# A change to a kernel

A Trainium2 kernel in Tile for eight cores. Each change is traced through the code before it is run; then its result is given, and at the end why.

## The inputs

From the reference program:

~~~python
kernel_name = 'mk_macaron_d1_jaxref_r4_72aa84'
~~~

The reference program's inputs, by name, type and shape, before any split over the cores:

~~~text
L0_attn_x: bfloat16 [8, 512, 512]
L0_attn_W_q: bfloat16 [512, 512]
L0_attn_W_k: bfloat16 [512, 128]
L0_attn_W_v: bfloat16 [512, 128]
L0_attn_W_o: bfloat16 [512, 512]
L0_ffn_w_gate: bfloat16 [512, 2048]
L0_ffn_w_up: bfloat16 [512, 2048]
L0_ffn_w_down: bfloat16 [2048, 512]
~~~

## The kernel

This version passes the check below.

~~~python
import numpy as np
import concourse.bass as bass
from concourse import mybir
BF = mybir.dt.bfloat16
F16 = mybir.dt.float16
F32 = mybir.dt.float32
I16 = mybir.dt.int16
U16 = mybir.dt.uint16
Alu = mybir.AluOpType
Act = mybir.ActivationFunctionType
AX = mybir.AxisListType.X
D, S, I = 512, 512, 2048
EPS = 1e-5
def input_shard_spec():
    return {"L0_attn_x": (("core_a", "core_b", "hbm"), None, None)}
def _tables():
    half = 16
    freqs = 1.0 / 10000.0 ** (np.arange(half, dtype=np.float32) / half)
    ang = np.arange(S, dtype=np.float32)[:, None] * freqs[None, :]
    cos, sin = np.cos(ang).astype(np.float32), np.sin(ang).astype(np.float32)
    c = np.zeros((32, S), np.float32)
    s = np.zeros((32, S), np.float32)
    c[0::2], c[1::2] = cos.T, cos.T
    s[0::2], s[1::2] = -sin.T, sin.T
    swap = np.zeros((128, 128), np.float32)
    for i in range(128):
        swap[i, i ^ 1] = 1.0
    r = np.float32(32.0 ** -0.25)
    return np.tile(c, (4, 1)) * r, np.tile(s, (4, 1)) * r, swap, np.eye(128, dtype=np.float32)
def kernel(tc, ins, outs):
    nc = tc.nc
    x_in = ins["L0_attn_x"]
    out = outs[0]
    V, A, G, PE = nc.vector, nc.scalar, nc.gpsimd, nc.tensor
    const = tc.sbuf_pool(name="const", bufs=1)
    work = tc.sbuf_pool(name="work", bufs=2)
    psum = tc.psum_pool(name="psum", bufs=1)
    with const as cp, work as wp, psum as pp:
        head = tc.manual_schedule()
        head.__enter__()
        xb = [cp.tile([128, D], BF, name=f"xb{t}") for t in range(4)]
        xr = x_in[0].rearrange("(t p) d -> t p d", p=128)
        ctab, stab, swapm, eye = _tables()
        ident = cp.tile([128, 128], F16, name="ident")
        swp = cp.tile([128, 128], F16, name="swp")
        cos_t = cp.tile([128, S], F16, name="cos_t")
        sin_t = cp.tile([128, S], F16, name="sin_t")
        wg = [cp.tile([128, 4, 512], BF, name=f"wg{b}") for b in range(4)]
        wu = [cp.tile([128, 4, 512], BF, name=f"wu{b}") for b in range(4)]
        wd = [cp.tile([128, 4, 512], BF, name=f"wd{b}") for b in range(4)]
        wq = cp.tile([128, 4, 512], BF, name="wq")
        wk = cp.tile([128, 4, 128], BF, name="wk")
        wv = cp.tile([128, 4, 128], BF, name="wv")
        wo = cp.tile([128, 4, 512], BF, name="wo")
        gr = ins["L0_ffn_w_gate"].rearrange("(k p) i -> p k i", p=128)
        ur = ins["L0_ffn_w_up"].rearrange("(k p) i -> p k i", p=128)
        dr = ins["L0_ffn_w_down"].rearrange("(b p j) h -> b p j h", p=128, j=4)
        def ld_g(e, b):
            e.dma_start(out=wg[b][:], in_=gr[:, :, b * 512:(b + 1) * 512])
        def ld_u(e, b):
            e.dma_start(out=wu[b][:], in_=ur[:, :, b * 512:(b + 1) * 512])
        def ld_d(e, b):
            e.dma_start(out=wd[b][:], in_=dr[b])
        def ld_w(e, dst, name):
            e.dma_start(out=dst[:], in_=ins[name].rearrange("(k p) i -> p k i", p=128))
        sy, sc = nc.sync, nc.scalar
        sy.dma_start(out=xb[0][:], in_=xr[0])
        sc.dma_start(out=xb[1][:], in_=xr[1])
        G.dma_start(out=ident[:], in_=nc.inline_tensor(eye, name="eye_c")[:, :])
        ld_g(sy, 0)
        ld_u(sc, 0)
        sy.dma_start(out=xb[2][:], in_=xr[2])
        sy.dma_start(out=xb[3][:], in_=xr[3])
        ld_g(sy, 1)
        ld_u(sy, 1)
        ld_d(sy, 0)
        ld_g(sy, 2)
        ld_u(sy, 2)
        ld_d(sy, 1)
        ld_g(sy, 3)
        ld_u(sy, 3)
        ld_d(sy, 2)
        ld_d(sy, 3)
        ld_w(sy, wk, "L0_attn_W_k")
        ld_w(sy, wq, "L0_attn_W_q")
        ld_w(sy, wv, "L0_attn_W_v")
        ld_w(sy, wo, "L0_attn_W_o")
        G.dma_start(out=swp[:], in_=nc.inline_tensor(swapm, name="swap_c")[:, :])
        G.dma_start(out=cos_t[:], in_=nc.inline_tensor(ctab, name="cos_c")[:, :])
        G.dma_start(out=sin_t[:], in_=nc.inline_tensor(stab, name="sin_c")[:, :])
        two_eye = cp.tile([128, 128], BF, name="two_eye")
        G.dma_start(out=two_eye[:], in_=nc.inline_tensor(2.0 * eye, name="eye2_c")[:, :])
        nhalf = cp.tile([128, 1], F32, name="nhalf")
        G.memset(nhalf[:], -0.5)
        warm = cp.tile([128, 1], F32, name="warm")
        A.activation(warm[:], nhalf[:], Act.Silu)
        vv = cp.tile([128, 4, 4, 33], F16, name="vv")
        turn = [0]
        def bank(tag="sa"):
            return pp.tile([128, 512], F32, name="sa", tag="sa", bufs=6)
        def bank2():
            turn[0] = (turn[0] + 1) % 3
            tag = "sb" if turn[0] == 0 else "sa"
            return [bank(tag), bank(tag)]
        def acc_tile(i, shape):
            return pp.tile(shape, F32, name=f"acc{i}", tag=f"acc{i}", bufs=1)
        def ln_stats(src):
            st = wp.tile([128, 6], F32, name="bnst", tag="bnst", bufs=3)
            V.bn_stats(st[:], src)
            return src, st
        def ln_rstd(sv):
            src, st = sv
            mv = wp.tile([128, 2], F32, name="bnmv", tag="bnmv", bufs=3)
            rs = wp.tile([128, 2], F32, name="bnrs", tag="bnrs", bufs=3)
            V.bn_aggr(mv[:], st[:])
            V.tensor_scalar(rs[:, 0:1], mv[:, 1:2], EPS, None, Alu.add)
            G.tensor_tensor(rs[:, 1:2], rs[:, 0:1], nhalf[:], Alu.pow)
            return src, mv, rs
        def ln_norm(sv):
            src, mv, rs = sv
            xn = wp.tile([128, D], F16, name="xn", tag="xn", bufs=3)
            V.tensor_scalar(xn[:], src, mv[:, 0:1], rs[:, 1:2], Alu.subtract, Alu.mult)
            return xn
        def ln_a(*srcs, eps=EPS):
            st = [ln_stats(x)[1] for x in srcs]
            mv = wp.tile([128, 2, 2], F32, name="bnmv2", tag="bnmv2", bufs=2)
            rs = wp.tile([128, 2, 2], F32, name="bnrs2", tag="bnrs2", bufs=2)
            for i in range(2):
                V.bn_aggr(mv[:, i, :], st[i][:])
            V.tensor_scalar(rs[:, 0, :], mv[:, :, 1], eps, None, Alu.add)
            G.tensor_tensor(rs[:, 1, :], rs[:, 0, :], nhalf[:].to_broadcast([128, 2]), Alu.pow)
            return [ln_norm((x, mv[:, i, :], rs[:, :, i])) for i, x in enumerate(srcs)]
        def t_tile(tag="sa"):
            return pp.tile([128, 4, 128], F16, name="tp", tag="sa" if tag == "sb" else tag, bufs=1 if tag == "acc0" else 6)
        def ln_b(xn, dstT, t, tag="sa"):
            tp = t_tile(tag)
            for k in range(4):
                PE.transpose(tp[:, k, :], xn[:, k * 128:(k + 1) * 128], ident[:])
            A.copy(dstT[:, :, t * 128:(t + 1) * 128], tp[:])
        class Ffn:
            def __init__(self, xT, c0, n, tanh=False):
                self.xT, self.c0, self.n, self.tanh = xT, c0, n, tanh
                self.s, self.hs = {}, {}
            def mm(self, ps, w, b, j0, js):
                n = self.n
                lw = w[b][:].rearrange("p k (c j) -> p k j c", j=4)
                for j in js:
                    for k in range(4):
                        PE.matmul(ps[:, j * n:(j + 1) * n], lhsT=lw[:, k, j0 + j, :],
                                  rhs=self.xT[:, k, self.c0:self.c0 + n], start=(k == 0), stop=(k == 3))
            def gu(self, b):
                n, J = self.n, 512 // self.n
                s16 = wp.tile([128, 4, n], F16, name="s16", tag="s16", bufs=3)
                u16 = wp.tile([128, 4, n], F16, name="u16", tag="u16", bufs=2)
                for j0 in range(0, 4, J):
                    gp, up = bank2()
                    self.mm(gp, wg, b, j0, range(J))
                    A.activation(s16[:, j0:j0 + J, :], gp[:].rearrange("p (j n) -> p j n", j=J), Act.Silu)
                    self.mm(up, wu, b, j0, range(J))
                    A.copy(u16[:, j0:j0 + J, :], up[:].rearrange("p (j n) -> p j n", j=J))
                self.s[b] = s16, u16
            def gu_steps(self, b):
                n = self.n
                s16 = wp.tile([128, 4, n], F16, name="s16", tag="s16", bufs=3)
                u16 = wp.tile([128, 4, n], F16, name="u16", tag="u16", bufs=2)
                self.s[b] = s16, u16
                gp = bank("sb")
                gv = gp[:].rearrange("p (j n) -> p j n", j=4)
                self.mm(gp, wg, b, 0, (0, 1))
                yield 1
                self.mm(gp, wg, b, 0, (2, 3))
                if self.tanh:
                    t16 = wp.tile([128, 4, n], F16, name="t16", tag="t16", bufs=1)
                    g16 = wp.tile([128, 4, n], F16, name="g16", tag="g16", bufs=1)
                    self.t16 = t16
                    A.activation(t16[:], gv, Act.Tanh, scale=0.5)
                    A.copy(g16[:], gv)
                    V.tensor_scalar(t16[:], t16[:], 1.0, None, Alu.add)
                    G.tensor_tensor(t16[:], t16[:], g16[:], Alu.mult)
                else:
                    A.activation(s16[:], gv, Act.Silu)
                yield 1
                up = bank("sb")
                self.mm(up, wu, b, 0, (0, 1))
                yield 1
                self.mm(up, wu, b, 0, (2, 3))
                A.copy(u16[:], up[:].rearrange("p (j n) -> p j n", j=4))
                if self.tanh:
                    G.tensor_tensor(s16[:], t16[:], u16[:], Alu.mult)
                yield 1
            def sp(self, b, hmul=None):
                for _ in self.sp_steps(b, hmul):
                    pass
            def sp_steps(self, b, hmul=None):
                n = self.n
                s16, u16 = self.s.pop(b)
                if self.tanh:
                    h = s16
                else:
                    h = wp.tile([128, 4, n], F16, name="h", tag="h", bufs=2)
                    V.tensor_tensor(h[:], s16[:], u16[:], Alu.mult)
                ab = wp.tile([128, 7, n], F16, name="ab", tag="ab", bufs=2)
                V.tensor_single_scalar(ab[:, 0:4, :].bitcast(U16), h[:].bitcast(U16), 0x7FFF, Alu.bitwise_and)
                V.tensor_scalar(ab[:, 4:7, :].bitcast(I16), ab[:, 0:3, :].bitcast(I16), 1, None, Alu.add)
                yield 1
                mx = wp.tile([128, 2, 2, n], F16, name="mx", tag="mx", bufs=1)
                V.tensor_tensor(mx[:, 0], ab[:, 2:5:2, :], ab[:, 3:6:2, :], Alu.max)
                V.tensor_tensor(mx[:, 1], ab[:, 2:5:2, :], ab[:, 3:6:2, :], Alu.min)
                yield 1
                th = wp.tile([128, 2, 2, n], F16, name="th", tag="th", bufs=1)
                a0 = ab[:, 1:5, :]
                pr = bass.AP(a0.tensor, a0.offset, [list(a0.ap[0]), [2 * n, 2], [3 * n, 2], [1, n]])
                def bc(i):
                    return mx[:, i].unsqueeze(2).to_broadcast([128, 2, 2, n])
                V.tensor_tensor(th[:], pr, bc(0), Alu.min)
                yield 1
                V.tensor_tensor(th[:], th[:], bc(1), Alu.max)
                mk = wp.tile([128, 4, n], F16, name="mk", tag="mk", bufs=2)
                V.tensor_tensor(mk[:], ab[:, 0:4, :], th[:].rearrange("p a b n -> p (a b) n"), Alu.is_ge)
                hs = wp.tile([128, 4, n], F16, name="hs", tag="hs", bufs=4)
                (hmul or G).tensor_tensor(hs[:], mk[:], h[:], Alu.mult)
                self.hs[b] = hs
                yield 1
            def dn(self, b, accs, res=None):
                hs = self.hs.pop(b)
                for tt, acc in enumerate(accs):
                    if b == 0 and res is not None:
                        PE.matmul(acc[:], lhsT=two_eye[:], rhs=res[tt][:], start=True, stop=False)
                    for j in range(4):
                        PE.matmul(acc[:], lhsT=hs[:, j, tt * 128:(tt + 1) * 128], rhs=wd[b][:, j, :],
                                  start=(b == 0 and j == 0 and res is None), stop=(b == 3 and j == 3))
        x1 = [cp.tile([128, D], F16, name=f"x1_{t}") for t in range(4)]
        x2 = [cp.tile([128, D], F32, name=f"x2_{t}") for t in range(4)]
        xT1 = cp.tile([128, 4, S], F16, name="xT1")
        xT2 = cp.tile([128, 4, S], F16, name="xT2")
        xT3 = xT1
        qT = [cp.tile([128, S], F16, name=f"qT{m}") for m in range(4)]
        kz = [cp.tile([128, S], F16, name=f"kz{g}") for g in range(4)]
        def rope_proj(dst, lw, c0):
            n = 256
            ps = bank()
            for k in range(4):
                PE.matmul(ps[:, 0:n], lhsT=lw(k), rhs=xT2[:, k, c0:c0 + n], start=(k == 0), stop=(k == 3))
            q16 = wp.tile([128, n], F16, name="q16", tag="q16", bufs=4)
            A.copy(q16[:], ps[:, 0:n])
            return q16, dst, c0
        def rope_fin(st):
            q16, dst, c0 = st
            n = 256
            ps = bank("sb")
            PE.matmul(ps[:, 0:n], lhsT=swp[:], rhs=q16[:], start=True, stop=True)
            t1 = wp.tile([128, n], F16, name="t1", tag="t1", bufs=2)
            t2 = wp.tile([128, n], F16, name="t2", tag="t2", bufs=2)
            G.tensor_tensor(t1[:], q16[:], cos_t[:, c0:c0 + n], Alu.mult)
            if dst is None and c0 > 0:
                V.tensor_tensor(t2[:], ps[:, 0:n], sin_t[:, c0:c0 + n], Alu.mult)
                for g in range(4):
                    r = slice(32 * g, 32 * g + 32)
                    V.tensor_tensor(kz[g][r, c0:c0 + n], t1[r, :], t2[r, :], Alu.add)
                return
            A.copy(t2[:], ps[:, 0:n])
            G.tensor_tensor(t2[:], t2[:], sin_t[:, c0:c0 + n], Alu.mult)
            if dst is None:
                G.tensor_tensor(t2[:], t2[:], t1[:], Alu.add)
                for g in range(4):
                    r = slice(32 * g, 32 * g + 32)
                    A.copy(kz[g][r, c0:c0 + n], t2[r, :])
            else:
                G.tensor_tensor(dst[:, c0:c0 + n], t1[:], t2[:], Alu.add)
        def k_proj(half):
            return rope_proj(None, lambda k: wk[:, k, :], half * 256)
        def q_proj(half, m):
            return rope_proj(qT[m], lambda k: wq[:, k, m * 128:(m + 1) * 128], half * 256)
        def v_proj(t):
            ps = bank()
            for k in range(4):
                PE.matmul(ps[:, 0:128], lhsT=xT2[:, k, t * 128:(t + 1) * 128], rhs=wv[:, k, :], start=(k == 0), stop=(k == 3))
            A.copy(vv[:, t, :, 0:32], ps[:, 0:128].rearrange("p (g d) -> p g d", g=4))
        def two():
            return [acc_tile(i, [128, 512]) for i in range(2)]
        def emit1(t0, acc):
            for i in range(2):
                V.scalar_tensor_tensor(x1[t0 + i][:], acc[i][:], 0.5, xb[t0 + i][:], Alu.mult, Alu.add)
            return ln_a(x1[t0][:], x1[t0 + 1][:])
        fa, fb = Ffn(xT1, 0, 256), Ffn(xT1, 256, 256)
        xn = ln_a(xb[0][:], xb[1][:])
        for t in range(2):
            ln_b(xn[t], xT1, t)
        fa.gu(0)
        xn = ln_a(xb[2][:], xb[3][:])
        for g in range(4):
            G.memset(kz[g][:], 0.0)
        G.memset(vv[:], 1.0)
        head.__exit__(None, None, None)
        fa.sp(0)
        for t in range(2):
            ln_b(xn[t], xT1, 2 + t)
        fa.gu(1)
        fa.sp(1)
        fa.gu(2)
        acc = two()
        fa.dn(0, acc)
        fa.sp(2)
        fa.gu(3)
        fa.dn(1, acc)
        fa.sp(3)
        fb.gu(0)
        fa.dn(2, acc)
        fb.sp(0)
        fb.gu(1)
        fa.dn(3, acc)
        xn = emit1(0, acc)
        fb.sp(1)
        fb.gu(2)
        acc = two()
        fb.dn(0, acc, xb[2:4])
        fb.sp(2)
        fb.gu(3)
        A.activation(warm[:], fb.s[3][0][:, 3, 255:256], Act.Exp)
        fb.dn(1, acc)
        for t in range(2):
            ln_b(xn[t], xT2, t)
        fb.sp(3, V)
        kp = k_proj(0)
        qp = [q_proj(0, m) for m in range(2)]
        fb.dn(2, acc)
        rope_fin(kp)
        v_proj(0)
        v_proj(1)
        with tc.manual_schedule(engines={mybir.EngineType.DVE, mybir.EngineType.Pool, mybir.EngineType.PE}):
            fb.dn(3, acc)
            xn = ln_a(acc[0][:], acc[1][:], eps=4.0 * EPS)
            for i in range(2):
                A.activation(x1[2 + i][:], acc[i][:], Act.Copy, scale=0.5)
            qp += [q_proj(0, m) for m in (2, 3)]
            rope_fin(qp[0])
            rope_fin(qp[1])
            for t in range(2):
                ln_b(xn[t], xT2, 2 + t)
            kp = k_proj(1)
            v_proj(2)
            rope_fin(kp)
            v_proj(3)
            rope_fin(qp[2])
            rope_fin(qp[3])
        pend, av, o16 = {}, {}, {}
        cur = {}
        AHEAD = 4
        def s_mm(i):
            t, m, g = i // 16, i // 4 % 4, i % 4
            ps = bank()
            PE.matmul(ps[:], lhsT=qT[m][:, t * 128:(t + 1) * 128], rhs=kz[g][:], start=True, stop=True)
            cur[i] = ps
        def score(i):
            t, m, g = i // 16, i // 4 % 4, i % 4
            if g == 0:
                cur["p"] = wp.tile([128, 4, 512], F16, name="p16", tag="p16", bufs=3)
                cur["n"] = wp.tile([128, 4], F32, name="nm", tag="nm", bufs=4)
            p16, nm, ps = cur["p"], cur["n"], cur.pop(i)
            V.tensor_reduce(nm[:, g:g + 1], ps[:], AX, Alu.max, negate=True)
            A.activation(p16[:, g, :], ps[:], Act.Exp, bias=nm[:, g:g + 1])
            if g == 3:
                pT = wp.tile([128, 16, 128], F16, name="pT", tag="pT", bufs=3)
                nc.sync.dma_start_transpose(pT[:], p16[:].rearrange("p g k -> p (g k)"))
                pend[t, m] = pT
        def av_steps(t, m):
            if m == 0:
                o16[t] = wp.tile([128, 16, 32], F16, name="o16", tag="o16", bufs=2)
            if m % 2 == 0:
                av[0] = acc_tile(1, [128, 8, 33])
            a = av[0]
            pT = pend.pop((t, m))
            for g in range(4):
                for kt in range(4):
                    PE.matmul(a[:, 4 * (m % 2) + g, :], lhsT=pT[:, 4 * g + kt, :], rhs=vv[:, kt, g, :],
                              start=(kt == 0), stop=(kt == 3))
                if g < 3:
                    yield 1
            if m % 2 == 1:
                rc = wp.tile([128, 8], F32, name="rc", tag="rc", bufs=2)
                V.reciprocal(rc[:], a[:, :, 32])
                V.tensor_tensor(o16[t][:, 4 * m - 4:4 * m + 4, :], a[:, :, 0:32],
                                rc[:].unsqueeze(2).to_broadcast([128, 8, 32]), Alu.mult)
            yield 1
        def fin_steps(t):
            tag = ("sb", "acc0", "sa", "sa")[t]
            tp = t_tile(tag)
            of = o16.pop(t)[:].rearrange("p h d -> p (h d)")
            for k in range(4):
                PE.transpose(tp[:, k, :], of[:, k * 128:(k + 1) * 128], ident[:])
            oT = wp.tile([128, 4, 128], F16, name="oT", tag="oT", bufs=2)
            A.copy(oT[:], tp[:])
            for _ in range(2 if t == 0 else 2):
                yield 1
            ps = acc_tile(0, [128, 512]) if tag == "acc0" else bank(tag)
            PE.matmul(ps[:], lhsT=ident[:], rhs=x1[t][:], start=True, stop=False)
            for k in range(4):
                PE.matmul(ps[:], lhsT=oT[:, k, :], rhs=wo[:, k, :], start=False, stop=(k == 3))
            for _ in range(1 if t == 0 else 1):
                yield 1
            sv = x2[t][:], ln_stats(ps[:])[1]
            A.copy(x2[t][:], ps[:])
            for _ in range(1 if t == 0 else 1):
                yield 1
            sv = ln_rstd(sv)
            for _ in range(1 if t == 0 else 1):
                yield 1
            xn = ln_norm(sv)
            for _ in range(2 if t == 0 else 1):
                yield 1
            ln_b(xn, xT3, t, "sa" if t else "sb")
        def q_steps(half, m):
            qp = q_proj(half, m)
            yield 1
            yield 1
            yield 1
            rope_fin(qp)
        yb = xb
        PIECES = [(0, 0, 512), (1, 0, 512), (2, 0, 512), (3, 0, 256), (3, 256, 256)]
        every = [cp.tile([128, 8, n], BF, name=f"every{i}") for i, (t, c, n) in enumerate(PIECES)]
        f2 = [Ffn(xT3, t * 128, 128, tanh=(t < 2)) for t in range(4)]
        acc2 = {}
        def emit2(p):
            t, c, n = PIECES[p]
            V.scalar_tensor_tensor(yb[t][:, c:c + n], acc2[p][:, 0:n], 0.25 if f2[t].tanh else 0.5,
                                   x2[t][:, c:c + n], Alu.mult, Alu.add)
        LAG = 2
        FIRST = 36
        live, spq, dnq, at = [], [], [], {}
        def start(sub, g):
            at.setdefault(sub, []).append(g)
        def dn_steps(i):
            t, b = divmod(i, 4)
            ps = [p for p in range(5) if PIECES[p][0] == t]
            if b == 0:
                for k, p in enumerate(ps):
                    acc2[p] = bank() if k else acc_tile(1 if t == 2 else 0, [128, 512])
            hs = f2[t].hs.pop(b)
            for p in ps:
                _, c, n = PIECES[p]
                for j in range(4):
                    PE.matmul(acc2[p][:, 0:n], lhsT=hs[:, j, :], rhs=wd[b][:, j, c:c + n],
                              start=(b == 0 and j == 0), stop=(b == 3 and j == 3))
                    if j % len(ps) == len(ps) - 1 and j < 3:
                        yield 1
                if b == 3:
                    emit2(p)
                    done.append(p)
                if p != ps[-1]:
                    yield 1
        done = []
        for s in range(16):
            start([11, 15, 19, 23, 27, 31, 35, 39, 43, 47, 51, 55, 59, 63, 67, 71][s], av_steps(s // 4, s % 4))
        for t in range(4):
            start([28, 44, 60, 76][t], fin_steps(t))
        for m in range(4):
            start([12, 17, 22, 26][m], q_steps(1, m))
        for u in range(16):
            start(FIRST + 4 * u, f2[u // 4].gu_steps(u % 4))
        sp_at = {FIRST + 4 * u + (8 if u < 8 else 4): u for u in range(7)}
        for u in range(7, 16):
            sp_at[FIRST + 4 * u + (7 if u == 7 else 5)] = u
        def run_sub(i):
            if i + AHEAD < 64:
                s_mm(i + AHEAD)
            if i < 64:
                score(i)
            live.extend(at.pop(i, []))
            if i in sp_at:
                u = sp_at.pop(i)
                spq.append((u, f2[u // 4].sp_steps(u % 4, V if u >= 8 else None)))
            for g in list(live):
                if not next(g, 0):
                    live.remove(g)
            for _ in range(len(spq)):
                u, g = spq[0]
                if not next(g, 0):
                    spq.pop(0)
                    dnq.append((i + 2 if u < 8 else i + 1 if u < 12 else FIRST + 64, dn_steps(u)))
                    if not spq:
                        break
            for _ in range(2 if i >= 72 and len(dnq) > 1 else 1):
                if dnq and dnq[0][0] <= i and not next(dnq[0][1], 0):
                    dnq.pop(0)
        OPEN = 70
        pool_order = tc.manual_schedule(engines={mybir.EngineType.Pool})
        step_order = tc.manual_schedule(engines={mybir.EngineType.PE, mybir.EngineType.DVE, mybir.EngineType.Activation})
        step_order.__enter__()
        for i in range(AHEAD):
            s_mm(i)
        for i in range(OPEN):
            if i == 36:
                step_order.__exit__(None, None, None)
            if i == 50:
                pool_order.__enter__()
            run_sub(i)
            if i == FIRST + 32:
                A.activation(warm[:], f2[1].t16[:, 3, 127:128], Act.Silu)
        orr = out.rearrange("r (t p) d -> t p r d", p=128)
        with tc.collective(replica_groups=[list(range(8))], shared_outs=[e[:] for e in every], sems=5) as cc:
            incs, got = {}, {}
            def send(p):
                t, c, n = PIECES[p]
                incs[p] = cc.remote_dma_broadcast_einops(every[p][:], yb[t][:, c:c + n], remote_sem=cc.sems[p], repeat="R p f -> S p R f")
            def recv(p):
                t, c, n = PIECES[p]
                cc.wait_inc(cc.sems[p], incs[p], acquire=[every[p][:]])
                nc.sync.dma_start(out=orr[t][:, :, c:c + n], in_=every[p][:])
            i = OPEN
            while at or live or spq or dnq or sp_at:
                run_sub(i)
                for p in done:
                    if p not in incs:
                        send(p)
                        got[p] = i + 5
                for p in list(got):
                    if got[p] <= i and p < 3:
                        recv(p)
                        got.pop(p)
                i += 1
            for p in sorted(got):
                recv(p)
        pool_order.__exit__(None, None, None)
~~~

## The check

Each version is built for the chip and then run in the instruction-level simulator with its race detector on. The run must end, and the outputs must be finite and agree with the reference within bounds. A version can fail by a data race, a semaphore race, a deadlock, NaN or inf, wrong values, a read of memory that it has not written, or a refusal by the build. The simulator fills memory that was never written with NaN and refuses most reads of bytes that still belong to an earlier tile. Tile gives a tile its slot at its first write; tiles of one tag take their slots in the order in which the code first writes them, while other ready work may be reordered; a deadlock over slots is found when the kernel is built.

## Change 1, to the kernel above

~~~diff
--- before.py
+++ after.py
@@ -374,9 +374,10 @@
                 for kt in range(4):
                     PE.matmul(a[:, 4 * (m % 2) + g, :], lhsT=pT[:, 4 * g + kt, :], rhs=vv[:, kt, g, :],
                               start=(kt == 0), stop=(kt == 3))
-                if g < 3:
+                if g < 3 and m != 3:
                     yield 1
             if m % 2 == 1:
+                yield 1
                 rc = wp.tile([128, 8], F32, name="rc", tag="rc", bufs=2)
                 V.reciprocal(rc[:], a[:, :, 32])
                 V.tensor_tensor(o16[t][:, 4 * m - 4:4 * m + 4, :], a[:, :, 0:32],
@@ -396,7 +397,7 @@
             PE.matmul(ps[:], lhsT=ident[:], rhs=x1[t][:], start=True, stop=False)
             for k in range(4):
                 PE.matmul(ps[:], lhsT=oT[:, k, :], rhs=wo[:, k, :], start=False, stop=(k == 3))
-            for _ in range(1 if t == 0 else 1):
+            for _ in range(2 if t == 0 else 1):
                 yield 1
             sv = x2[t][:], ln_stats(ps[:])[1]
             A.copy(x2[t][:], ps[:])
@@ -406,7 +407,7 @@
             for _ in range(1 if t == 0 else 1):
                 yield 1
             xn = ln_norm(sv)
-            for _ in range(2 if t == 0 else 1):
+            for _ in range(1 if t == 0 else 1):
                 yield 1
             ln_b(xn, xT3, t, "sa" if t else "sb")
         def q_steps(half, m):
@@ -425,7 +426,7 @@
             V.scalar_tensor_tensor(yb[t][:, c:c + n], acc2[p][:, 0:n], 0.25 if f2[t].tanh else 0.5,
                                    x2[t][:, c:c + n], Alu.mult, Alu.add)
         LAG = 2
-        FIRST = 36
+        FIRST = 35
         live, spq, dnq, at = [], [], [], {}
         def start(sub, g):
             at.setdefault(sub, []).append(g)
@@ -450,11 +451,11 @@
                     yield 1
         done = []
         for s in range(16):
-            start([11, 15, 19, 23, 27, 31, 35, 39, 43, 47, 51, 55, 59, 63, 67, 71][s], av_steps(s // 4, s % 4))
+            start([12, 16, 20, 24, 28, 32, 36, 39, 44, 48, 52, 55, 60, 64, 68, 71][s], av_steps(s // 4, s % 4))
         for t in range(4):
-            start([28, 44, 60, 76][t], fin_steps(t))
+            start([26, 42, 58, 74][t], fin_steps(t))
         for m in range(4):
-            start([12, 17, 22, 26][m], q_steps(1, m))
+            start([6, 10, 14, 18][m], q_steps(1, m))
         for u in range(16):
             start(FIRST + 4 * u, f2[u // 4].gu_steps(u % 4))
         sp_at = {FIRST + 4 * u + (8 if u < 8 else 4): u for u in range(7)}
@@ -484,7 +485,7 @@
                     dnq.pop(0)
         OPEN = 70
         pool_order = tc.manual_schedule(engines={mybir.EngineType.Pool})
-        step_order = tc.manual_schedule(engines={mybir.EngineType.PE, mybir.EngineType.DVE, mybir.EngineType.Activation})
+        step_order = tc.manual_schedule(engines={mybir.EngineType.PE, mybir.EngineType.DVE})
         step_order.__enter__()
         for i in range(AHEAD):
             s_mm(i)
~~~

### Trace

1. Hunks in order.
 - `av_steps`: for m = 3 the three inner yields go, and for odd m a yield is added before `V.reciprocal`. Touches tag `acc1`, `pT`, `rc`, `o16`.
 - `fin_steps`: for t = 0 the hold between the `ps` matmuls and `ln_stats(ps[:])` is 2 subs instead of 1. Touches tag `sa`.
 - `fin_steps`: for t = 0 the gap between `ln_norm` and `ln_b` falls from 2 to 1. Touches `xn`, `xT3`.
 - `FIRST` 36 → 35, which moves `gu_steps`, `sp_at`, the `dnq` limit and the warm Silu.
 - New starts for `av_steps`, `fin_steps`, `q_steps`.
 - `step_order` no longer holds Activation.

2. `av_steps` by hand, t = 0, starts 12, 16, 20, 24. m = 0 runs g0..g3 in subs 12–15. m = 1 runs g0..g3 in 16–19, and its `V.reciprocal(rc[:], a[:, :, 32])` falls in 20. m = 2 starts in 20 and rebinds `av[0] = acc_tile(1, ...)`. Does m = 1 then divide the wrong tile? No: `a` is a local bound in sub 16, and `live` lists m = 1 before m = 2, so the reciprocal and multiply are written before the new `acc1` tile's first matmul. PE then waits for DVE on the one `acc1` slot. DVE's earlier work in sub 20 is `tensor_reduce` of score 20, whose matmul was issued in sub 16, so there is no circle.

3. m = 3 issues sixteen matmuls in sub 24 and divides in 25. Middle trip, t = 1: 28, 32, 36, 39. m = 2 does g3 in 39, and m = 3 enters in 39 after it in `live`, so it uses the same `a`, with columns 4..7 after 0..3. Groups in the bank open and close one after another, so a `start` that clears the written-bits cannot hurt a finished sum; the Trainium skill's PSUM page says the bits are cleared and the data stays. Last trip, t = 3: 60, 64, 68, 71, with the division in 72.

4. `fin_steps(t)` pops `o16[t]` at 26, 42, 58, 74. The last `o16` writes are emitted in 25, 40, 56, 72. Each precedes its reader, so no half-filled tile is read.

5. `pT` has 3 slots. DMA s is written in sub 4s+3, inside `score`, before the `live` loop. For s = 3 that is sub 15, where pT(0) still has its g3 reads to come later in the same sub. (With a start of 11 the reads ended in sub 14.) Is this a deadlock? The blocked instruction is `nc.sync.dma_start_transpose`, on a queue which `step_order` does not hold. It needs PE's g3 of s = 0; ahead of that on PE in sub 15 is `s_mm(19)`, which needs an `sa` slot only. That slot comes from score reads whose exps write p16(3) or earlier; p16(3) needs DMA(0), long issuable. So PE reaches g3, pT(0) is released, and DMA(3) goes. Its consumer is sub 24. The same one-sub overlap recurs at 19, 23, 31 and 39 with the same shape. p16(6), in sub 24, waits on DMA(3), which waits on PE in sub 15: still no cycle. Reading pT(0) after the new tile is asked for is safe because the slot passes only once all accessors are done.

6. `sa`: all `bank` calls use tag `sa` with 6 slots, since the function ignores its argument. With `acc0` and `acc1` that makes 8 banks. After `s_mm(i+4)`, five score banks are live, four after `score(i)`. fin t = 0: `tp` in 26 is copied at once; `ps` is written in 28 and read in 30. Sub 29: scores 29..33 plus `ps` = 6. Sub 30: scores 30..34 plus `ps` = 6, then both free up. Does any `q_steps` bank join? The starts 6, 10, 14, 18 finish with `rope_fin` in 9, 13, 17, 21, so none does. `gu_steps` begins in 35. The longer hold just fits.

7. Later `sa` use: `gu_steps` holds one bank between subs, e.g. sub 56: scores 56..60 plus `gp` = 6. fin t = 2: `tp` in 58 comes after u = 5 has released `up` (its last step precedes it in `live`): 4 + 1. Its `ps` in 60 meets scores 61..63 and one `gp`: 5. No overflow.

8. `xT3` before use: fin t = 0 steps are 26, 27, 28, 29, 30, 31, 32 and `ln_b` in 33; u = 0 starts in 35. t = 1: `ln_b` in 48, u = 4 in 51. t = 2: 64 against 67. t = 3: 80 against 83. All columns are written before they are read.

9. `acc0`: fin t = 1 uses it in 42 (`tp`) and 44 (`ps`), read in 45. dn of u = 0: `sp_at` 43, exhausted in 47, limit 49, so it takes `acc0` in 49. `acc1` for t = 2: u = 8 enters at 72, later than the last `av` read in 72 by several subs before dn. Later tenants follow `dnq` order.

10. `sp`/`dn` keep their distance relative to `FIRST`. Only `i >= 72` is absolute, so double draining begins one relative sub later, at which u = 5's dn ends one sub later; `hs` has 4 slots and dn trails by about two. The warm read of `f2[1].t16` is in 67, after its last write in 64. `OPEN` stays 70, where piece 0 (done in 64) is sent on the first loop pass; piece 1 is sent when it appears in `done`.

11. `qT[m]` columns 256.. are written by Pool in subs 9–21, and first read by `s_mm(32)` in sub 28. `xT2` was filled earlier.

12. Activation freed from order until sub 36: could reordering break a read? Data and slot dependencies of exps, copies and `oT` are tracked, and first writes of a tag keep code order. PE and DVE order agrees with code order, in which step 6 found a free slot for every first write. No stuck point follows.

13. Weighing: arithmetic is unchanged and no operand is new. The riskiest access is DMA(3) into pT ahead of the last read of pT(0); it is closed by being on `nc.sync`, outside `manual_schedule(engines={PE, DVE})`. Next is `sa` at exactly 6 in subs 29 and 30, closed by `q_steps` ending in 21. The forecast is a pass.

Verdict before the run: it passes the check (chance of passing: 86 in 100).

### Result

The version passed the check.

## Why change 1 passed

A near version deadlocked:

~~~text
concourse.bass_interp.DeadlockException: Deadlock detected!
Tile acc1_1325 (needed by I-1326, InstMatmult from kernel.py::375) is waiting for a slot of tag 'acc1' (without tag= or offset=, a tile's tag is its name) of pool 'psum' (bufs=1); all of that tag's slots are held by acc1_1252.
Tile pT_1334 (needed by I-1335, InstDmaTransposeAnt from kernel.py::364) is waiting for a slot of tag 'pT' (without tag= or offset=, a tile's tag is its name) of pool 'work' (bufs=3); all of that tag's slots are held by pT_1187, pT_1237, pT_1280.
If the tiles on a line above must be live at the same time, raise bufs= for their tag or give some of them another tag.
[cut]
~~~

From that version to this one:

~~~diff
--- before.py
+++ after.py
@@ -375,5 +375,5 @@
                     PE.matmul(a[:, 4 * (m % 2) + g, :], lhsT=pT[:, 4 * g + kt, :], rhs=vv[:, kt, g, :],
                               start=(kt == 0), stop=(kt == 3))
-                if g < 3 and (t, m) != (0, 3):
+                if g < 3 and m != 3:
                     yield 1
             if m % 2 == 1:
@@ -452,7 +452,7 @@
         done = []
         for s in range(16):
-            start([12, 16, 20, 24, 28, 32, 34, 38, 42, 46, 50, 54, 58, 62, 66, 70][s], av_steps(s // 4, s % 4))
+            start([12, 16, 20, 24, 28, 32, 36, 39, 44, 48, 52, 55, 60, 64, 68, 71][s], av_steps(s // 4, s % 4))
         for t in range(4):
-            start([26, 43, 59, 75][t], fin_steps(t))
+            start([26, 42, 58, 74][t], fin_steps(t))
         for m in range(4):
             start([6, 10, 14, 18][m], q_steps(1, m))
~~~

The riskiest place is the single `acc1` slot (`bufs=1`), handed from m = 1 to m = 2 of one t. The rule comes from the code plus the settled slot rule: while PE's order is fixed, no first write of a new `acc1` tile may precede a remaining PE access of the old one.

In this version s = 5 starts at 32. It issues g0..g3 in subs 32–35, and its `V.reciprocal` and multiply are written in 36. Start 36 for s = 6 puts `av[0] = acc_tile(1, [128, 8, 33])` after them, because s = 5 stands earlier in `live`. The other hand-overs are spaced the same way: 16/20, 48/52, 64/68.

The near version started s = 6 at 34. The first matmul of acc1_1325 then preceded the s = 5 matmuls of sub 35 and the division in 36. `step_order` held PE until sub 36, so that matmul waited for acc1_1252, which later PE work had yet to finish using. The message names this pair.

Its second line is likely a consequence. The transpose of sub 35 needs the slot of s = 5's `pT`, whose last reads stand behind the stuck matmul.

On a chip. No chip run of this version is shown, and a pass in the simulator leaves that open.

The trace in hindsight. The forecast was right. Step 2 decided it: it asks about the `acc1` hand-over and closes it with the `live` order, worked at sub 20. Step 3 lists "28, 32, 36, 39" but leaves unwritten that the division of the 32 start falls in 36, the trip where the near version broke. Step 13 ranks the `pT` transpose as riskiest; the near run puts `acc1` first.

Step 5's "recurs at 19, 23, 31 and 39" is incomplete: subs 35, 47, 51, 55 and 63 overlap in the same way. The pass settles the `pT` and `sa` doubts of steps 5 to 7 and the freed Activation order of step 12 for the build and simulator. Step 12 leans on the scheduler's tracking, which is not printed. It also credits step 6 with a free slot for every first write, while step 6 counts only tag `sa`. Step 9 calls u = 8's entry at 72 later than a read in that same sub; only its dn, which takes `acc1`, comes later.

To carry over. When start times of interleaved generators move and a tag has one slot, compare each new tile's first-write sub with the sub of the old tile's last access, on every trip, while manual order holds that engine.
